# A change to a kernel

A Trainium2 kernel in raw Bass for eight cores. Each change is traced through the code before it is run; then its result is given, and at the end why.

## The inputs

From the reference program:

~~~python
kernel_name = 'mk_prb_d1_jaxref_1024_6a1c0f'
def setup_inputs(seed: int = 0):
    np.random.seed(seed)
    _w = jnp.asarray
    def _L0_attn_setup():
        import math
        import jax, jax.numpy as jnp
        import numpy as np
        H = 16
        def get_alibi_slopes(n):
            def pow2_slopes(n):
                start = 2 ** (-2 ** (-(math.log2(n) - 3)))
                return [start * start ** i for i in range(n)]
            if math.log2(n).is_integer():
                return pow2_slopes(n)
            c = 2 ** math.floor(math.log2(n))
            return pow2_slopes(c) + get_alibi_slopes(2 * c)[0::2][:n - c]
        def alibi_bias(num_heads, L, dtype=jnp.float32):
            slopes = jnp.asarray(get_alibi_slopes(num_heads), dtype=dtype)
            pos = jnp.arange(L)
            rel = (pos[None, :] - pos[:, None]).astype(dtype)
            bias = slopes[:, None, None] * rel[None, :, :]
            causal = pos[None, :] <= pos[:, None]
            return jnp.where(causal[None, :, :], bias, -jnp.inf)
        key = jax.random.key(seed)
        ks = jax.random.split(key, 4)
        D = 1024
        B, L = (2, 2048)
        s_in = 1.0 / math.sqrt(D)
        return {'x': jax.random.normal(ks[0], (B, L, D), dtype=jnp.float32), 'w_in': jax.random.normal(ks[1], (D, 3 * D), dtype=jnp.float32) * s_in, 'b_in': jnp.zeros((3 * D,), dtype=jnp.float32), 'w_out': jax.random.normal(ks[2], (D, D), dtype=jnp.float32) * s_in, 'b_out': jnp.zeros((D,), dtype=jnp.float32)}
    _L0_attn_in = _L0_attn_setup()
    def _L0_ffn_setup():
        import jax, jax.numpy as jnp
        import numpy as np
        HIDDEN = 1024
        INNER = 4096
        def _weight_quant(w):
            scale = 1.0 / jnp.clip(jnp.mean(jnp.abs(w)), 1e-05)
            wq = jnp.clip(jnp.round(w * scale), -1.0, 1.0) / scale
            return w + jax.lax.stop_gradient(wq - w)
        def _act_quant(x):
            scale = 127.0 / jnp.clip(jnp.max(jnp.abs(x), axis=-1, keepdims=True), 1e-05)
            xq = jnp.clip(jnp.round(x * scale), -128.0, 127.0) / scale
            return x + jax.lax.stop_gradient(xq - x)
        def _bitlinear(x, w):
            return jnp.einsum('bsi,oi->bso', _act_quant(x), _weight_quant(w))
        key = jax.random.key(seed)
        k0, k1, k2, k3 = jax.random.split(key, 4)
        x = jax.random.normal(k0, (4, 2048, HIDDEN), dtype=jnp.float32)
        w_gate = jax.random.normal(k1, (INNER, HIDDEN), dtype=jnp.float32) / np.sqrt(HIDDEN)
        w_up = jax.random.normal(k2, (INNER, HIDDEN), dtype=jnp.float32) / np.sqrt(HIDDEN)
        w_down = jax.random.normal(k3, (HIDDEN, INNER), dtype=jnp.float32) / np.sqrt(INNER)
        return {'x': x, 'w_gate': w_gate, 'w_up': w_up, 'w_down': w_down}
    _L0_ffn_in = _L0_ffn_setup()
    _d = {
        "L0_attn_x": _L0_attn_in["x"],
        "L0_attn_w_in": _L0_attn_in["w_in"],
        "L0_attn_b_in": _L0_attn_in["b_in"],
        "L0_attn_w_out": _L0_attn_in["w_out"],
        "L0_attn_b_out": _L0_attn_in["b_out"],
        "L0_ffn_w_gate": _L0_ffn_in["w_gate"],
        "L0_ffn_w_up": _L0_ffn_in["w_up"],
        "L0_ffn_w_down": _L0_ffn_in["w_down"],
    }
    _x0 = _d["L0_attn_x"]
    _d["L0_attn_x"] = jax.random.normal(jax.random.fold_in(jax.random.key(seed), 1), (8, 2048, 1024), dtype=_x0.dtype)
    del _x0
    return _d
~~~

## The kernel

This version passes the check below. Parts that the changes do not touch are left out, as marked.

~~~python
import contextlib
import numpy as np
import ml_dtypes
import concourse.bass as bass
import concourse.mybir as mybir
from concourse.bass_utils import run_bass_kernel_spmd
BFNP = ml_dtypes.bfloat16
F32 = mybir.dt.float32
BF16 = mybir.dt.bfloat16
F8 = mybir.dt.float8e4
AF = mybir.ActivationFunctionType
ALU = mybir.AluOpType
AX = mybir.AxisListType
L, D, H, DH, INNER = 2048, 1024, 16, 64, 4096
NT, ND, NO = L // 128, D // 128, INNER // 128
NB = 6
LAG = 12
MAGIC = float(np.float32(1.5 * 2 ** 23))
EPS = 1e-5
SLOPES = [2.0 ** (-(h + 1) * 0.5) for h in range(H)]
GWH = [128, 256, 256, 512, 512] + [512] * 11
WTH = [127.0 + 45.0 / s for s in SLOPES]
SBANK = {0: (2, 3), 1: (4, 5)}
SEQ = [0, 7, 1, 6, 2, 5, 3, 4]
def head(s, loc):
    return 2 * SEQ[s] + loc
PBANK = (6, 7)
def attn_plan(h, qh):
    gw, W = GWH[h], WTH[h]
    steps = []
    for j in (2 * qh, 2 * qh + 1):
        for ki in range(4 * j + 4):
            k0 = 128 * ki
            exps, mask = [], None
            for qg0 in range(512 * j, 512 * j + 512, gw):
                if qg0 + gw > k0 and qg0 - k0 <= W:
                    exps.append((max(qg0, k0), qg0 + gw, qg0 - k0))
                    if k0 >= qg0:
# ... lines 39 to 47 left out
PLAN = {(h, qh): attn_plan(h, qh) for h in range(H) for qh in range(2)}
EB_COLS = {}
# ... lines 50 to 54 left out
N_EB = len(EB_COLS)
LN_ABS = 16
def chunk_order():
    order = [("abs", 0, r) for r in range(32)]
    for c in range(32):
        order += [("code", 0, c), ("abs", 1, c)]
    order += [("code", 1, c) for c in range(32)]
    order += [("abs", 2, r) for r in range(32)]
    order += [("code", 2, c) for c in range(32)]
    return order
CHUNKS = chunk_order()
CHUNK_N = {chunk: n for n, chunk in enumerate(CHUNKS)}
N_ATTN = CHUNK_N[("abs", 2, 0)]
def attn_units():
    groups = [[("abs", 0, r)] for r in range(LN_ABS, 32)]
    groups += [[("mean", 0)]]
    groups += [[("code", 0, c), ("abs", 1, c)] for c in range(32)]
    groups += [[("mean", 1)]]
    groups += [[("code", 1, c)] for c in range(32)]
    return groups
def attn_order():
# ... lines 76 to 81 left out
    def proj(s):
        nonlocal projs
        order.append(("proj", s, projs // 2, projs % 2))
        projs += 1
    def pv(s, qh, key):
        for loc in range(2):
            if key in PLAN[(head(s, loc), qh)]:
                order.append(("pv", s, qh, loc) + key)
        for loc in range(2):
            st = PLAN[(head(s, loc), qh)].get(key)
            if st is not None and st["last"]:
                if key[0] % 2 == 0:
                    while norm and norm[0][1][1] <= 2 * s + qh - 2:
                        order.append(norm.pop(0)[1])
                order.append(("evac", s, loc, key[0]))
    def spent(s, qh, key):
        us = 0.35
        for loc in range(2):
            st = PLAN[(head(s, loc), qh)].get(key)
            if st is not None:
                us += sum(0.17 + 0.00083 * (q1 - q0) for q0, q1, _ in st["exps"])
        return us
    for s in range(8):
# ... lines 105 to 107 left out
        for qh in range(2):
            keys = keyss[(s, qh)]
            for si, key in enumerate(keys):
# ... lines 111 to 114 left out
                now += spent(s, qh, key)
                while s < 7 and projs < (16 * done) // total:
                    proj(s + 1)
                while norm and norm[0][0] <= now:
                    order.append(norm.pop(0)[1])
                while unit < min(len(units), len(units) * step // (every - 12)):
                    if units[unit][0][0] == "mean" and projs % 2 == 1:
                        proj(s + 1)
                    order.extend(units[unit])
# ... lines 124 to 137 left out
ORDER = attn_order()
# ... lines 139 to 156 left out
AT = step_counts()
def make_consts():
    kl = np.arange(128, dtype=np.float64)
    eb = np.zeros((128, N_EB), dtype=np.float32)
    for (h, delta), c in EB_COLS.items():
        eb[:, c] = (SLOPES[h] * (kl - delta - GWH[h] / 2)).astype(np.float32)
    m01 = (np.arange(128)[:, None] <= np.arange(128)[None, :]).astype(BFNP)
    return eb, m01, np.eye(128).astype(BFNP)
class Sig:
    def __init__(self, sem):
        self.sem = sem
        self.n = 0
    def inc(self, ins, by=1):
        ins.then_inc(self.sem, by)
        self.n += by
    def settled(self, e):
        e.wait_ge(self.sem, self.n)
class Kernel:
# ... lines 175 to 206 left out
    def memory(self):
        nc = self.nc
        ar = nc.alloc_sbuf_tensor("ar", [128, 106144], BF16)
        def b(off, cols, parts=128):
            return ar[0:parts, off:off + cols]
        def f(off, cols, parts=128):
            return ar[0:parts, off:off + 2 * cols].bitcast(F32)
# ... lines 214 to 235 left out
        A = (o + 2560 + 15) // 16 * 16
        X = A + 16384
        V = X + 16384
        WO = V + 16640
        QK = WO + 8192
        WK = QK + 8192
        PB = WK + 4096
        OU = PB + 3072
        RB = OU + 8192
        WB = RB + 4096
        WS = WB + 2048 * NB
# ... lines 247 to 249 left out
        self.junk = b(WS + 4096, 1024)
        self.wv = b(A, 8192)
        self.xt = [f(A + 8192 + 2048 * i, 1024) for i in range(4)]
        self.xn = [f(OU + 2048 * i, 1024) for i in range(2)]
        self.ident = b(PB, 128)
        self.xb = [b(RB + 1024 * i, 1024) for i in range(2)]
        self.nb = [b(RB + 2048 + 1024 * i, 1024) for i in range(2)]
        self.xnfm = b(X, 16384)
        self.afm = [b(A + 2048 * c, 2048) for c in range(ND)]
        self.wo = b(WO, 8192)
        self.v_sb = b(V, NT * 1040)
        self.q_fm = [b(QK + 4096 * i, 2048) for i in range(2)]
        self.k_fm = [b(QK + 2048 + 4096 * i, 2048) for i in range(2)]
        self.wqk = [b(WK + 2048 * i, 2048) for i in range(2)]
        self.p_sb = [[b(PB + 1536 * l + 512 * i, 512) for i in range(3)] for l in range(2)]
        self.o_un = [f(OU + 4096 * l, 2048, 65) for l in range(2)]
        self.rbc = [f(RB + 2048 * l, 1024, 64) for l in range(2)]
        self.oacc = [f(QK + 2048 * i, 1024) for i in range(4)]
        self.mg = b(X, 16384)
        self.mu = b(V, 16384)
        self.md = b(A, 16384)
        self.h2 = [f(WO, 4096), f(QK, 4096)]
        self.n2b = [b(WK + 2048 * i, 2048) for i in range(2)]
        self.nT = [b(PB + 1024 * i, 1024) for i in range(3)]
        self.n2T = [b(OU + 4096 * i, 4096) for i in range(2)]
        self.acc = [f(WB + 2048 * i, 1024) for i in range(2)]
        self.xr = [f(WB + 8192 + 2048 * i, 1024) for i in range(2)]
        self.ys = [f(WB + 4096 + 2048 * i, 1024) for i in range(2)]
        self.P = [nc.alloc_psum_tensor(f"pb{i}", [128, 512], F32) for i in range(8)]
    def signals(self):
        def sems(names):
            return {n: self.stack.enter_context(self.nc.semaphore(n)) for n in names.split()}
        self.d = sems("d_const d_bqk d_bias d_wv d_wo d_wqk0 d_wqk1 d_x0 d_x1 d_x2 d_x3 d_id d_n0 d_n1 "
                      "d_w0 d_w1 d_w2 d_w3 d_w4 d_w5 d_code0 d_code1 d_code2 d_code3 d_sums0 d_sums1 d_rec d_rbc d_mgT d_muT d_mdT "
                      "d_acc0 d_acc1 d_acc2 d_acc3 d_nT0 d_nT1 d_nT2 d_n2s0 d_n2s1 d_n2T0 d_n2T1 "
                      "d_res0 d_res1 d_y0 d_y1")
        self.pe = sems("pe_xT pe_v pe_qk pe_score pe_pv pe_wsum pe_wbc pe_out pe_gate pe_up pe_down")
        self.act = sems("act_sqrt act_xn act_y act_vout act_exp act_abs act_out act_silu")
        self.dve = sems("dve_own dve_xT dve_var dve_rstd dve_amax dve_qs dve_nb dve_qk dve_mask dve_evac dve_recip dve_norm "
                        "dve_wsum dve_wrec dve_wsv dve_code dve_out dve_dq dve_h dve_n2b dve_y")
        self.gp = sems("gp_xb")
    def chunk_read(self, e, n):
        kind, w, i = CHUNKS[n]
        if kind == "abs":
            e.wait_ge(self.act["act_abs"], 32 * w + i + 1)
        else:
            e.wait_ge(self.dve["dve_code"], 32 * w + i + 1)
    def chunk_landed(self, e, n):
        e.wait_ge(self.d["d_w%d" % (n % NB)], 16 * (n // NB + 1))
    def sync(self, e):
        self.loaded = self.stored = 0
        xv = self.x.rearrange("(t p) d -> t p d", p=128)
        e.dma_start(out=self.ident, in_=self.c_id[:]).then_inc(self.d["d_id"], 16)
        for t in range(4):
            e.dma_start(out=self.xt[t], in_=xv[t]).then_inc(self.d["d_x%d" % t], 16)
        e.dma_start(out=self.eb, in_=self.c_eb[:]).then_inc(self.d["d_const"], 16)
        e.dma_start(out=self.m01, in_=self.c_m01[:]).then_inc(self.d["d_const"], 16)
        for t in range(NT):
            if 2 <= t < NT - 2:
                e.wait_ge(self.dve["dve_nb"], t - 1)
                e.dma_start(out=self.xt[(t + 2) % 4], in_=xv[t + 2]).then_inc(self.d["d_x%d" % ((t + 2) % 4)], 16)
            self.sp_loads(e, min(t + 1, LN_ABS))
        self.sp_loads(e, N_ATTN)
        e.wait_ge(self.pe["pe_qk"], 64)
        self.sp_codes_stored(e, 64)
        e.dma_start(out=self.mg.rearrange("p (c t) -> p c t", c=4),
                    in_=self.s_mg.rearrange("t (c p) -> t c p", c=4), transpose=True).then_inc(self.d["d_mgT"], 16)
        self.sp_loads(e, N_ATTN + NB)
        e.wait_ge(self.pe["pe_pv"], self.N_PV)
        e.dma_start(out=self.mu.rearrange("p (c t) -> p c t", c=4),
                    in_=self.s_mu.rearrange("t (c p) -> t c p", c=4), transpose=True).then_inc(self.d["d_muT"], 16)
        e.wait_ge(self.d["d_n0"], 16 * 8)
        e.wait_ge(self.d["d_n1"], 16 * 8)
        for t in range(3):
            self.sp_nT(e, t)
        av = self.s_acc.rearrange("(t p) d -> t p d", p=128)
        for t in range(NT + LAG - 1):
            if t < 3:
                self.sp_loads(e, N_ATTN + 8 * (t + 2))
            elif t < 11:
                self.sp_loads(e, N_ATTN + 32 + 4 * (t - 2))
            if t + 3 < NT:
                self.sp_nT(e, t + 3)
            if t in (5, 7, 9, 11):
                k = (t - 5) // 2
                if k == 0:
                    e.wait_ge(self.pe["pe_out"], 32)
                self.sp_codes_stored(e, 64 + 8 * (k + 1))
                e.dma_start(out=self.md.rearrange("p (c t) -> p c t", c=16)[:, 4 * k:4 * k + 4, :],
                            in_=self.s_md[:, 512 * k:512 * k + 512].rearrange("t (c p) -> t c p", c=4),
                            transpose=True).then_inc(self.d["d_mdT"], 16)
            s = t - LAG + 1
            if s >= 0:
                par = s % 2
                e.wait_ge(self.d["d_n2s0"], 16 * (s + 1))
                e.wait_ge(self.d["d_n2s1"], 16 * (s + 1))
                if s >= 2:
                    e.wait_ge(self.pe["pe_down"], 2 * (s - 1))
                e.dma_start(out=self.n2T[par].rearrange("p (c t) -> p c t", c=NO),
                            in_=self.s_n2[128 * s:128 * s + 128, :].rearrange("t (c p) -> t c p", c=NO),
                            transpose=True).then_inc(self.d["d_n2T%d" % par], 16)
                if s < 2:
                    e.wait_ge(self.dve["dve_code"], 96)
                    for i in range(4):
                        e.wait_ge(self.d["d_acc%d" % i], 16 * 4)
                else:
                    e.wait_ge(self.dve["dve_y"], 2 * (s - 1))
                e.dma_start(out=self.acc[par], in_=av[s]).then_inc(self.d["d_res%d" % par], 16)
                e.dma_start(out=self.xr[par], in_=xv[s]).then_inc(self.d["d_res%d" % par], 16)
    def sp_loads(self, e, upto):
        for n in range(self.loaded, upto):
            if n >= NB:
                self.chunk_read(e, n - NB)
                kind, w, c = CHUNKS[n - NB]
                if kind == "code":
                    self.sp_codes(e, 32 * w + c + 1)
            _, w, c = CHUNKS[n]
            src = self.wsrc[w][c] if w < 2 else self.wsrc[w][c // 8, c % 8]
            e.dma_start(out=self.wqb[n % NB], in_=src).then_inc(self.d["d_w%d" % (n % NB)], 16)
        self.loaded = upto
    def sp_codes(self, e, upto):
        for done in range(self.stored, upto):
            w, c = divmod(done, 32)
            e.wait_ge(self.dve["dve_code"], done + 1)
            e.dma_start(out=self.wdst[w][c] if w < 2 else self.wdst[w][c // 8, c % 8],
                        in_=self.wqm[done % 4]).then_inc(self.d["d_code%d" % (done % 4)], 16)
        self.stored = max(self.stored, upto)
    def sp_codes_stored(self, e, n):
        self.sp_codes(e, n)
        for i in range(4):
            e.wait_ge(self.d["d_code%d" % i], 4 * n)
    def sp_nT(self, e, t):
        if t >= 3:
            e.wait_ge(self.pe["pe_up"], 8 * (t - 2))
        e.dma_start(out=self.nT[t % 3].rearrange("p (c t) -> p c t", c=ND),
                    in_=self.s_n[128 * t:128 * t + 128, :].rearrange("t (c p) -> t c p", c=ND),
                    transpose=True).then_inc(self.d["d_nT%d" % (t % 3)], 16)
    def tensor(self, e):
        e.wait_ge(self.d["d_id"], 16)
        e.wait_ge(self.dve["dve_own"], 1)
        self.pe_xT(e, 0)
        e.wait_ge(self.d["d_bias"], 32)
        for t in range(NT):
            if t + 1 < NT:
                self.pe_xT(e, t + 1)
            e.wait_ge(self.dve["dve_xT"], t + 1)
            for half in range(2):
                k = 2 * t + half
                if t == 0:
                    e.wait_ge(self.d["d_wv"], 16 * (half + 1))
                if k >= 4:
                    e.wait_ge(self.act["act_vout"], k - 3)
                for c in range(ND):
                    e.matmul(self.P[k % 4][:], self.xnfm[:, 2048 * c + 128 * t:2048 * c + 128 * t + 128],
                             self.wv[:, 1024 * c + 512 * half:1024 * c + 512 * half + 512],
                             start=(c == 0), stop=False)
                e.matmul(self.P[k % 4][:], self.ones_row, self.bv_row[0:1, 512 * half:512 * half + 512],
                         start=False, stop=True).then_inc(self.pe["pe_v"], 1)
            if t % 4 == 3:
                for half in range(4):
                    self.pe_proj(e, 0, t // 2 - 1 + half // 2, half % 2)
        e.wait_ge(self.act["act_vout"], 2 * NT)
        e.wait_ge(self.d["d_const"], 32)
        for ev in ORDER:
            if ev[0] == "proj":
                self.pe_proj(e, *ev[1:])
            elif ev[0] == "score":
                self.pe_score(e, ev[1:])
            elif ev[0] == "pv":
                self.pe_pv(e, ev[1:])
            elif ev[0] == "mean":
                self.pe_mean(e, ev[1])
        e.wait_ge(self.d["d_wo"], 16)
        e.wait_ge(self.act["act_exp"], self.N_EXP)
        for t in range(NT):
            if t % 8 == 0:
                e.wait_ge(self.dve["dve_norm"], 30 if t == 0 else 32)
            for half in range(2):
                k = 2 * t + half
                if t >= 2:
                    e.wait_ge((self.act["act_out"], self.dve["dve_out"])[half], t - 1)
                for c in range(ND):
                    e.matmul(self.P[2 + k % 4][:], self.afm[c][:, 128 * t:128 * t + 128],
                             self.wo[:, 1024 * c + 512 * half:1024 * c + 512 * half + 512],
                             start=(c == 0), stop=False)
                e.matmul(self.P[2 + k % 4][:], self.ones_row, self.bo_row[0:1, 512 * half:512 * half + 512],
                         start=False, stop=True).then_inc(self.pe["pe_out"], 1)
        mg = self.mg.bitcast(F8).rearrange("p (c t o) -> p c o t", c=4, o=2)
        mu = self.mu.bitcast(F8).rearrange("p (c t o) -> p c o t", c=4, o=2)
        md = self.md.bitcast(F8).rearrange("p (c t o) -> p c o t", c=16, o=2)
        for t in range(NT + LAG):
            if t < NT:
                e.wait_ge(self.d["d_nT%d" % (t % 3)], 16 * (t // 3 + 1))
                for codes, sem, landed in ((mg, "pe_gate", "d_mgT"), (mu, "pe_up", "d_muT")):
                    if t == 0:
                        e.wait_ge(self.d[landed], 16)
                    for oc in range(8):
                        g = 16 * t + oc + (0 if sem == "pe_gate" else 8)
                        self.pe_ring(e, g)
                        for c in range(ND):
                            ins = e.matmul(self.P[g % 6][:], self.nT[t % 3][:, 128 * c:128 * c + 128],
                                           codes[:, c // 2, c % 2, 512 * oc:512 * oc + 512],
                                           start=(c == 0), stop=(c == ND - 1))
                        ins.then_inc(self.pe[sem], 1)
                        if t == 4 and sem == "pe_gate" and oc == 0:
                            self.pe_sum(e, 2)
                        if t == 4 and sem == "pe_gate" and oc == 6:
                            self.pe_bcast(e, 2)
            s = t - LAG
            if s >= 0:
                if s == 0:
                    e.wait_ge(self.d["d_mdT"], 64)
                    e.wait_ge(self.dve["dve_wsv"], 3)
                e.wait_ge(self.d["d_n2T%d" % (s % 2)], 16 * (s // 2 + 1))
                for half in range(2):
                    if s >= 1:
                        e.wait_ge(self.dve["dve_y"], 2 * s - 1 + half)
                    for c in range(NO):
                        ins = e.matmul(self.P[6 + half][:], self.n2T[s % 2][:, 128 * c:128 * c + 128],
                                       md[:, c // 2, c % 2, 512 * half:512 * half + 512],
                                       start=(c == 0), stop=(c == NO - 1))
                    ins.then_inc(self.pe["pe_down"], 1)
    def pe_xT(self, e, t):
        e.wait_ge(self.gp["gp_xb"], t + 1)
        if t >= 2:
            e.wait_ge(self.dve["dve_xT"], t - 1)
        bank = self.P[4 + t % 2][:].bitcast(BF16)
        for c in range(ND):
            ins = e.transpose(bank[:, 128 * c:128 * c + 128], self.xb[t % 2][:, 128 * c:128 * c + 128], self.ident)
        ins.then_inc(self.pe["pe_xT"], 1)
    def pe_ring(self, e, g):
        if g < 6:
            e.wait_ge(self.act["act_out"], NT)
            e.wait_ge(self.dve["dve_out"], NT)
            return
        t, i = divmod(g - 6, 16)
        if i < 8:
            e.wait_ge(self.act["act_silu"], 8 * t + i + 1)
        else:
            e.wait_ge(self.dve["dve_h"], 8 * t + i - 7)
    def pe_sum(self, e, w):
        e.wait_ge(self.dve["dve_wsum"], w + 1)
        e.matmul(self.P[7][0:1, 0:1], self.accs[:, 32:33], self.ones_col, start=True, stop=True).then_inc(self.pe["pe_wsum"], 1)
    def pe_bcast(self, e, w):
        e.wait_ge(self.dve["dve_wrec"], w + 1)
        e.matmul(self.P[7][0:128, 2:4], self.ones_row128[0:1, :], self.accs[0:1, 33:35],
                 start=True, stop=True).then_inc(self.pe["pe_wbc"], 1)
    def pe_mean(self, e, w):
        e.wait_ge(self.dve["dve_qk"], self.qk_before[w])
        self.pe_sum(e, w)
        self.pe_bcast(e, w)
    def pe_proj(self, e, hp, k, half):
        g = 8 * hp + k
        tc, qk = divmod(k, 2)
        if half == 0:
            if k == 0:
                e.wait_ge(self.d["d_wqk%d" % (hp % 2)], 32 * (hp // 2 + 1))
            if g >= 2:
                e.wait_ge(self.dve["dve_qk"], g - 1)
            if qk == 1 and self.wbc_before.get((hp, k), 0):
                e.wait_ge(self.dve["dve_wsv"], self.wbc_before[(hp, k)])
        for c in range(4 * half, 4 * half + 4):
            ins = e.matmul(self.P[PBANK[qk]][:], self.wqk[hp % 2][:, 1024 * qk + 128 * c:1024 * qk + 128 * c + 128],
                           self.xnfm[:, 2048 * c + 512 * tc:2048 * c + 512 * tc + 512],
                           start=(c == 0), stop=(c == ND - 1))
        if half == 1:
            ins.then_inc(self.pe["pe_qk"], 1)
    def pe_score(self, e, key):
        hp, qh, loc, j, ki = key
        st = PLAN[(head(hp, loc), qh)][(j, ki)]
        at = AT[key]
        if j == 0 and ki == 0:
            e.wait_ge(self.dve["dve_qk"], 8 * hp + 8)
        if self.exp_of_bank[key]:
            e.wait_ge(self.act["act_exp"], self.exp_of_bank[key])
        a, z = st["wlo"], st["whi"]
        e.matmul(self.P[at["bank"]][0:128, 0:z - a],
                 self.k_fm[hp % 2][64 * loc:64 * loc + 64, 128 * ki:128 * ki + 128],
                 self.q_fm[hp % 2][64 * loc:64 * loc + 64, a:z],
                 start=True, stop=True, tile_position=(64 * loc, 0)).then_inc(self.pe["pe_score"], 1)
    def pe_pv(self, e, key):
        hp, qh, loc, j, ki = key
        st = PLAN[(head(hp, loc), qh)][(j, ki)]
        at = AT[key]
        e.wait_ge(self.act["act_exp"], at["exp"])
        if at["mask"]:
            e.wait_ge(self.dve["dve_mask"], at["mask"])
        if st["first"] and self.evac_of_bank[key]:
            e.wait_ge(self.dve["dve_evac"], self.evac_of_bank[key])
        h = head(hp, loc)
        a, z = st["wlo"] - 512 * j, st["whi"] - 512 * j
        e.matmul(self.P[loc][0:65, a:z], self.v_sb[:, 1040 * ki + 65 * h:1040 * ki + 65 * h + 65],
                 self.p_sb[loc][at["ring"]][:, a:z], start=st["first"], stop=st["last"],
                 skip_group_check=True).then_inc(self.pe["pe_pv"], 1)
    def scalar(self, e):
        e.wait_ge(self.dve["dve_own"], 1)
        for i in range(NT + 3):
            if i < NT:
                e.wait_ge(self.dve["dve_var"], i + 1)
                e.activation(out=self.rstd[:, i:i + 1], in_=self.var[:, i:i + 1], func=AF.Sqrt).then_inc(self.act["act_sqrt"], 1)
            if 1 <= i <= NT:
                t = i - 1
                e.wait_ge(self.dve["dve_qs"], t + 1)
                e.wait_ge(self.act["act_xn"], t + 1)
                e.activation(out=self.xt[t % 4], in_=self.xn[t % 2], func=AF.Identity,
                             scale=self.qs[:, t:t + 1], bias=self.magic).then_inc(self.act["act_y"], 1)
            if i >= 3:
                t = i - 3
                for half in range(2):
                    k = 2 * t + half
                    o = 1040 * t + 520 * half
                    e.wait_ge(self.pe["pe_v"], k + 1)
                    e.copy(out=self.v_sb[:, o:o + 520].rearrange("p (h d) -> p h d", d=65)[:, :, 0:64],
                           in_=self.P[k % 4][:].rearrange("p (h d) -> p h d", d=64)).then_inc(self.act["act_vout"], 1)
            if i < NT:
                e.wait_ge(self.dve["dve_rstd"], i + 1)
                if i >= 2:
                    e.wait_ge(self.dve["dve_amax"], i - 1)
                    e.wait_ge(self.gp["gp_xb"], i - 1)
                    e.wait_ge(self.act["act_y"], i - 1)
                e.activation(out=self.xn[i % 2], in_=self.xt[i % 4], func=AF.Identity,
                             scale=self.rstd[:, i:i + 1], bias=self.shift[:, i:i + 1]).then_inc(self.act["act_xn"], 1)
            if 1 <= i <= LN_ABS:
                self.act_abs(e, 0, i - 1)
        for ev in ORDER:
            if ev[0] == "score":
                self.act_exp(e, ev[1:])
            elif ev[0] == "abs":
                self.act_abs(e, ev[1], ev[2])
        e.wait_ge(self.pe["pe_score"], self.N_EXP)
        av = self.s_acc.rearrange("(t p) d -> t p d", p=128)
        for t in range(NT + 1):
            if t < NT:
                if t >= 4:
                    e.wait_ge(self.d["d_acc%d" % (t % 4)], 16 * (t // 4))
                e.wait_ge(self.pe["pe_out"], 2 * t + 1)
                e.copy(out=self.oacc[t % 4][:, 0:512], in_=self.P[2 + 2 * (t % 2)][:]).then_inc(self.act["act_out"], 1)
            if t > 0:
                e.wait_ge(self.act["act_out"], t)
                e.wait_ge(self.dve["dve_out"], t)
                e.dma_start(out=av[t - 1], in_=self.oacc[(t - 1) % 4]).then_inc(self.d["d_acc%d" % ((t - 1) % 4)], 16)
        e.wait_ge(self.dve["dve_dq"], 1)
        for t in range(NT):
            if t == 1:
                for i in range(4):
                    e.wait_ge(self.d["d_acc%d" % i], 16 * 4)
            if t >= 2:
                e.wait_ge(self.dve["dve_n2b"], 2 * (t - 1))
            for oc in range(8):
                e.wait_ge(self.pe["pe_gate"], 8 * t + oc + 1)
                e.activation(out=self.h2[t % 2][:, 512 * oc:512 * oc + 512], in_=self.P[(16 * t + oc) % 6][:], func=AF.Silu,
                             scale=self.dqg[:, t:t + 1]).then_inc(self.act["act_silu"], 1)
                if t < 4:
                    self.act_abs(e, 2, 8 * t + oc)
    def act_abs(self, e, w, r):
        n = CHUNK_N[("abs", w, r)]
        self.chunk_landed(e, n)
        if r == 0 and w > 0:
            e.wait_ge(self.dve["dve_wsum"], w)
        if w + r > 0:
            e.wait_ge(self.act["act_abs"], 32 * w + r)
        e.activation(out=self.junk, in_=self.wqb[n % NB], func=AF.Abs,
                     accum_out=self.accs[:, r:r + 1]).then_inc(self.act["act_abs"], 1)
    def act_exp(self, e, key):
        hp, qh, loc, j, ki = key
        st = PLAN[(head(hp, loc), qh)][(j, ki)]
        at = AT[key]
        h = head(hp, loc)
        e.wait_ge(self.pe["pe_score"], at["score"])
        if self.pv_of_buffer[key]:
            e.wait_ge(self.pe["pe_pv"], self.pv_of_buffer[key])
        for q0, q1, delta in st["exps"]:
            col = EB_COLS[(h, delta)]
            ins = e.activation(out=self.p_sb[loc][at["ring"]][:, q0 - 512 * j:q1 - 512 * j],
                               in_=self.P[at["bank"]][0:128, q0 - st["wlo"]:q1 - st["wlo"]],
                               func=AF.Exp, bias=self.eb[:, col:col + 1])
        ins.then_inc(self.act["act_exp"], 1)
    def vector(self, e):
        own = self.own = Sig(self.dve["dve_own"])
        e.memset(self.magic, MAGIC)
        e.memset(self.qscale, 0.125)
        e.memset(self.ones_col, 1.0)
        e.memset(self.ones_row128, 1.0)
        e.memset(self.v_sb.rearrange("p (h d) -> p h d", d=65)[:, :, 64:65], 1.0)
        own.inc(e.memset(self.ones_row, 1.0))
        for i in range(NT + 2):
            if i < NT:
                self.dve_stats(e, i)
            if 1 <= i <= NT:
                self.dve_amax(e, i - 1)
            if i < NT:
                self.dve_rstd(e, i)
            if 1 <= i <= NT:
                t = i - 1
                e.wait_ge(self.pe["pe_xT"], t + 1)
                e.tensor_copy(out=self.xnfm.rearrange("p (c t) -> p c t", c=ND)[:, :, 128 * t:128 * t + 128],
                              in_=self.P[4 + t % 2][:].bitcast(BF16).rearrange("p (c t) -> p c t", c=ND)).then_inc(self.dve["dve_xT"], 1)
            if i >= 2:
                t = i - 2
                e.wait_ge(self.act["act_y"], t + 1)
                if t >= 2:
                    e.wait_ge(self.d["d_n%d" % (t % 2)], 16 * (t // 2))
                e.tensor_scalar(out=self.nb[t % 2].rearrange("t (c o p) -> t c o p", c=4, o=2),
                                in0=self.xt[t % 4].rearrange("t (c p o) -> t c o p", c=4, o=2), scalar1=MAGIC, scalar2=None,
                                op0=ALU.subtract).then_inc(self.dve["dve_nb"], 1)
            if i == 5:
                e.wait_ge(self.d["d_bqk"], 32)
                own.inc(e.tensor_scalar_mul(out=self.b_qk[:, 0:8], in0=self.b_qk[:, 0:8], scalar1=0.125))
                own.settled(e)
            if i >= 6 and i % 4 == 2:
                self.dve_qk(e, 0, i // 2 - 3)
                self.dve_qk(e, 0, i // 2 - 2)
        self.dve_qk(e, 0, 6)
        self.dve_qk(e, 0, 7)
        for ev in ORDER:
            if ev[0] == "score":
                self.dve_mask(e, ev[1:])
            elif ev[0] == "proj":
                if ev[3] == 1:
                    self.dve_qk(e, ev[1], ev[2])
            elif ev[0] == "evac":
                _, hp, loc, j = ev
                e.wait_ge(self.pe["pe_pv"], self.pv_of_evac[ev])
                i = 2 * hp + j // 2
                if i >= 2:
                    e.wait_ge(self.dve["dve_norm"], 2 * (i - 1))
                e.tensor_copy(out=self.o_un[loc][:, 512 * j:512 * j + 512],
                              in_=self.P[loc][0:65, :]).then_inc(self.dve["dve_evac"], 1)
            elif ev[0] == "nrec":
                self.dve_nrec(e, ev[1])
            elif ev[0] == "nmul":
                self.dve_nmul(e, ev[1], ev[2])
            elif ev[0] == "mean":
                self.dve_sum(e, ev[1])
                self.dve_mean(e, ev[1])
            elif ev[0] == "code":
                self.dve_code(e, ev[1], ev[2])
        for t in range(NT):
            if t >= 4:
                e.wait_ge(self.d["d_acc%d" % (t % 4)], 16 * (t // 4))
            e.wait_ge(self.pe["pe_out"], 2 * t + 2)
            e.tensor_copy(out=self.oacc[t % 4][:, 512:1024], in_=self.P[3 + 2 * (t % 2)][:]).then_inc(self.dve["dve_out"], 1)
            if t == 1:
                self.dve_nrec(e, 15)
            if t in (5, 6):
                self.dve_nmul(e, 15, t - 5)
        own.inc(e.tensor_scalar(out=self.dqg, in0=self.dq1, scalar1=self.mav[0], scalar2=None, op0=ALU.mult))
        own.inc(e.tensor_scalar(out=self.dqu, in0=self.dq1, scalar1=self.mav[1], scalar2=None, op0=ALU.mult))
        own.settled(e)
        e.memset(self.st, 0.0).then_inc(self.dve["dve_dq"], 1)
        for t in range(NT + LAG):
            if t < NT:
                self.dve_up(e, t)
                if t == 3:
                    self.dve_sum(e, 2)
                self.dve_quant(e, t)
                if t == 3:
                    self.dve_mean(e, 2)
            if t >= LAG:
                self.dve_y(e, t - LAG)
    def dve_nrec(self, e, i):
        e.wait_ge(self.d["d_sums%d" % (i % 2)], 32 * (i // 2 + 1))
        e.reciprocal(out=self.sums[i % 2], in_=self.sums[i % 2]).then_inc(self.dve["dve_recip"], 1)
    def dve_nmul(self, e, i, loc):
        c0 = 1024 * (i % 2)
        e.wait_ge(self.d["d_rbc"], 32 * (i + 1))
        e.wait_ge(self.dve["dve_evac"], 4 * (i + 1))
        e.tensor_tensor(out=self.afm[SEQ[i // 2]][64 * loc:64 * loc + 64, c0:c0 + 1024], in0=self.o_un[loc][0:64, c0:c0 + 1024],
                        in1=self.rbc[loc], op=ALU.mult).then_inc(self.dve["dve_norm"], 1)
    def dve_stats(self, e, t):
        own = self.own
        e.wait_ge(self.d["d_x%d" % (t % 4)], 16 * (t // 4 + 1))
        for i in range(2):
            own.inc(e.bn_stats(out=self.bst[:, 6 * i:6 * i + 6], in_=self.xt[t % 4][:, 512 * i:512 * i + 512]))
        own.settled(e)
        own.inc(e.bn_aggr(out=self.mv, in_=self.bst))
        own.settled(e)
        e.tensor_scalar(out=self.var[:, t:t + 1], in0=self.mv[:, 1:2], scalar1=EPS, scalar2=None,
                        op0=ALU.add).then_inc(self.dve["dve_var"], 1)
    def dve_rstd(self, e, t):
        own, a, v = self.own, self.ln, self.var[:, t:t + 1]
        rs = self.rstd[:, t:t + 1]
        e.wait_ge(self.act["act_sqrt"], t + 1)
        own.inc(e.reciprocal(out=rs, in_=rs))
        own.settled(e)
        own.inc(e.scalar_tensor_tensor(out=a, in0=rs, scalar=v, in1=rs, op0=ALU.mult, op1=ALU.mult))
        own.settled(e)
        own.inc(e.tensor_scalar(out=a, in0=a, scalar1=-0.5, scalar2=1.5, op0=ALU.mult, op1=ALU.add))
        own.settled(e)
        own.inc(e.tensor_tensor(out=rs, in0=rs, in1=a, op=ALU.mult))
        own.settled(e)
        e.scalar_tensor_tensor(out=self.shift[:, t:t + 1], in0=self.mv[:, 0:1], scalar=-1.0, in1=rs,
                               op0=ALU.mult, op1=ALU.mult).then_inc(self.dve["dve_rstd"], 1)
    def dve_amax(self, e, t):
        own = self.own
        amax, qs = self.amax[:, t:t + 1], self.qs[:, t:t + 1]
        e.wait_ge(self.act["act_xn"], t + 1)
        e.reduce_max(out=amax, in_=self.xn[t % 2], axis=AX.X, apply_absolute_value=True).then_inc(self.dve["dve_amax"], 1)
        e.wait_ge(self.dve["dve_amax"], t + 1)
        own.inc(e.tensor_scalar_max(out=amax, in0=amax, scalar1=1e-5))
        own.settled(e)
        own.inc(e.tensor_scalar_mul(out=self.dq1[:, t:t + 1], in0=amax, scalar1=1.0 / 127.0))
        own.inc(e.reciprocal(out=qs, in_=amax))
        own.settled(e)
        e.tensor_scalar_mul(out=qs, in0=qs, scalar1=127.0).then_inc(self.dve["dve_qs"], 1)
    def dve_up(self, e, t):
        hs = self.h2[t % 2]
        for oc in range(8):
            e.wait_ge(self.pe["pe_up"], 8 * t + oc + 1)
            e.wait_ge(self.act["act_silu"], 8 * t + oc + 1)
            e.scalar_tensor_tensor(out=hs[:, 512 * oc:512 * oc + 512], in0=self.P[(16 * t + 8 + oc) % 6][:],
                                   scalar=self.dqu[:, t:t + 1], in1=hs[:, 512 * oc:512 * oc + 512],
                                   op0=ALU.mult, op1=ALU.mult).then_inc(self.dve["dve_h"], 1)
            if 4 <= t < 12 and oc % 2 == 1:
                self.dve_code(e, 2, 4 * (t - 4) + oc // 2)
    def dve_quant(self, e, t):
        own, hs = self.own, self.h2[t % 2]
        s = self.st[:, 2 + t % 2:3 + t % 2]
        e.wait_ge(self.dve["dve_h"], 8 * t + 8)
        own.inc(e.reduce_max(out=s, in_=hs, axis=AX.X, apply_absolute_value=True))
        own.settled(e)
        own.inc(e.tensor_scalar_max(out=s, in0=s, scalar1=1e-5))
        own.settled(e)
        own.inc(e.tensor_scalar_mul(out=self.dq2[:, t:t + 1], in0=s, scalar1=1.0 / 127.0))
        own.inc(e.reciprocal(out=s, in_=s))
        own.settled(e)
        own.inc(e.tensor_scalar_mul(out=s, in0=s, scalar1=127.0))
        own.settled(e)
        own.inc(e.tensor_scalar(out=hs, in0=hs, scalar1=s, scalar2=MAGIC, op0=ALU.mult, op1=ALU.add))
        own.settled(e)
        for hf in range(2):
            if t >= 1:
                e.wait_ge(self.d["d_n2s%d" % hf], 16 * t)
            e.tensor_scalar(out=self.n2b[hf].rearrange("t (c o p) -> t c o p", c=8, o=2),
                            in0=hs[:, 2048 * hf:2048 * hf + 2048].rearrange("t (c p o) -> t c o p", c=8, o=2),
                            scalar1=MAGIC, scalar2=None, op0=ALU.subtract).then_inc(self.dve["dve_n2b"], 1)
    def dve_y(self, e, s):
        own, par = self.own, s % 2
        own.inc(e.tensor_scalar(out=self.ddq[:, s:s + 1], in0=self.dq2[:, s:s + 1], scalar1=self.mav[2], scalar2=None, op0=ALU.mult))
        own.settled(e)
        e.wait_ge(self.d["d_res%d" % par], 32 * (s // 2 + 1))
        own.inc(e.tensor_tensor(out=self.acc[par], in0=self.acc[par], in1=self.xr[par], op=ALU.add))
        own.settled(e)
        if s >= 2:
            e.wait_ge(self.d["d_y%d" % par], 16 * (s // 2))
        for half in range(2):
            e.wait_ge(self.pe["pe_down"], 2 * s + half + 1)
            e.scalar_tensor_tensor(out=self.ys[par][:, 512 * half:512 * half + 512], in0=self.P[6 + half][:],
                                   scalar=self.ddq[:, s:s + 1], in1=self.acc[par][:, 512 * half:512 * half + 512],
                                   op0=ALU.mult, op1=ALU.add).then_inc(self.dve["dve_y"], 1)
    def dve_sum(self, e, w):
        a = self.accs
        e.wait_ge(self.act["act_abs"], 32 * (w + 1))
        e.reduce_sum(out=a[:, 32:33], in_=a[:, 0:32], axis=AX.X).then_inc(self.dve["dve_wsum"], 1)
    def dve_mean(self, e, w):
        own, a = self.own, self.accs
        e.wait_ge(self.pe["pe_wsum"], w + 1)
        own.inc(e.tensor_scalar_mul(out=a[0:1, 33:34], in0=self.P[7][0:1, 0:1], scalar1=1.0 / (4096.0 * 1024)))
        own.settled(e)
        own.inc(e.tensor_scalar_max(out=a[0:1, 33:34], in0=a[0:1, 33:34], scalar1=1e-5))
        own.settled(e)
        e.reciprocal(out=a[0:1, 34:35], in_=a[0:1, 33:34]).then_inc(self.dve["dve_wrec"], 1)
        e.wait_ge(self.pe["pe_wbc"], w + 1)
        e.tensor_copy(out=self.mav[w], in_=self.P[7][0:128, 2:3])
        e.tensor_copy(out=self.wsv[w], in_=self.P[7][0:128, 3:4]).then_inc(self.dve["dve_wsv"], 1)
        e.wait_ge(self.dve["dve_wsv"], w + 1)
    def dve_code(self, e, w, c):
        own, n, done = self.own, CHUNK_N[("code", w, c)], 32 * w + c
        self.chunk_landed(e, n)
        if done:
            e.wait_ge(self.dve["dve_code"], done)
        own.inc(e.tensor_scalar(out=self.wqs[0], in0=self.wqb[n % NB], scalar1=self.wsv[w], scalar2=0.5, op0=ALU.mult, op1=ALU.is_gt))
        own.inc(e.tensor_scalar(out=self.wqs[1], in0=self.wqb[n % NB], scalar1=self.wsv[w], scalar2=-0.5, op0=ALU.mult, op1=ALU.is_lt))
        own.settled(e)
        if done >= 4:
            e.wait_ge(self.d["d_code%d" % (done % 4)], 16 * (done // 4))
        e.tensor_tensor(out=self.wqm[done % 4].bitcast(F8), in0=self.wqs[0], in1=self.wqs[1],
                        op=ALU.subtract, saturate=False).then_inc(self.dve["dve_code"], 1)
    def dve_mask(self, e, key):
        hp, qh, loc, j, ki = key
        st = PLAN[(head(hp, loc), qh)][(j, ki)]
        at = AT[key]
        if not at["mask"]:
            return
        pbuf = self.p_sb[loc][at["ring"]]
        e.wait_ge(self.act["act_exp"], at["exp"])
        m = st["mask"] - 512 * j
        e.tensor_tensor(out=pbuf[:, m:m + 128], in0=pbuf[:, m:m + 128], in1=self.m01,
                        op=ALU.mult).then_inc(self.dve["dve_mask"], 1)
    def dve_qk(self, e, hp, k):
        tc, qk = divmod(k, 2)
        par = hp % 2
        e.wait_ge(self.pe["pe_qk"], 8 * hp + k + 1)
        bank, bias = self.P[PBANK[qk]], self.b_qk[:, 8 * qk + SEQ[hp]:8 * qk + SEQ[hp] + 1]
        if qk == 0:
            e.tensor_scalar(out=self.q_fm[par][:, 512 * tc:512 * tc + 512], in0=bank[:], scalar1=self.qscale,
                            scalar2=bias, op0=ALU.mult, op1=ALU.add).then_inc(self.dve["dve_qk"], 1)
        else:
            e.tensor_scalar(out=self.k_fm[par][:, 512 * tc:512 * tc + 512], in0=bank[:], scalar1=bias,
                            scalar2=None, op0=ALU.add).then_inc(self.dve["dve_qk"], 1)
    def gpsimd(self, e):
        for half in range(2):
# ... lines 852 to 860 left out
        for i in range(NT + 2):
            if i < NT:
                e.wait_ge(self.act["act_xn"], i + 1)
                if i >= 2:
                    e.wait_ge(self.pe["pe_xT"], i - 1)
                e.tensor_copy(out=self.xb[i % 2], in_=self.xn[i % 2]).then_inc(self.gp["gp_xb"], 1)
            if i >= 2:
# ... lines 868 to 902 left out
    def gp_nrec(self, e, i):
        e.wait_ge(self.dve["dve_recip"], i + 1)
        e.dma_start(out=self.s_rec[i].rearrange("l (p f) -> p l f", f=8),
                    in_=self.sums[i % 2].rearrange("p (l f) -> p l f", l=2)).then_inc(self.d["d_rec"], 16)
    def gp_nbc(self, e, i):
        e.wait_ge(self.d["d_rec"], 16 * (i + 1))
        if i > 0:
            e.wait_ge(self.dve["dve_norm"], 2 * i)
        for loc in range(2):
            e.dma_start(out=self.rbc[loc],
                        in_=self.s_rec[i, loc][None, :].broadcast_to([64, 1024])).then_inc(self.d["d_rbc"], 16)
    def gp_wqk(self, e, s):
        if s >= 2:
            e.wait_ge(self.pe["pe_qk"], 8 * (s - 1))
        for qk in range(2):
            c0 = D * qk + 128 * SEQ[s]
            e.dma_start(out=self.wqk[s % 2][:, 1024 * qk:1024 * qk + 1024].rearrange("p (c f) -> p c f", f=128),
                        in_=self.w_in[:, c0:c0 + 128].rearrange("(c p) f -> p c f", p=128)).then_inc(self.d["d_wqk%d" % (s % 2)], 16)
# ... lines 921 to 950 left out
    def build(self):
        self.counts()
        with self.stack:
            with self.nc.Block() as block:
                block.sync(self.sync)
                block.tensor(self.tensor)
                block.vector(self.vector)
                block.scalar(self.scalar)
                block.gpsimd(self.gpsimd)
        return self.nc
BUILT = {}
def program():
    if "nc" not in BUILT:
        BUILT["nc"] = Kernel().build()
    return BUILT["nc"]
# ... lines 966 to 981 left out
~~~

## The check

Each version is built for the chip and then run in the instruction-level simulator with its race detector on. The run must end, and the outputs must be finite and agree with the reference within bounds. A version can fail by a data race, a semaphore race, a deadlock, NaN or inf, wrong values, a read of memory that it has not written, or a refusal by the build. The simulator fills memory that was never written with NaN and refuses most reads of bytes that still belong to an earlier tile.

## Change 1, to the kernel above

~~~diff
--- before.py
+++ after.py
@@ -387,11 +387,12 @@
     def tensor(self, e):
         e.wait_ge(self.d["d_id"], 16)
         e.wait_ge(self.dve["dve_own"], 1)
-        self.pe_xT(e, 0)
+        for t in range(3):
+            self.pe_xT(e, t)
         e.wait_ge(self.d["d_bias"], 32)
         for t in range(NT):
-            if t + 1 < NT:
-                self.pe_xT(e, t + 1)
+            if t + 3 < NT:
+                self.pe_xT(e, t + 3)
             e.wait_ge(self.dve["dve_xT"], t + 1)
             for half in range(2):
                 k = 2 * t + half
@@ -543,7 +544,7 @@
                  skip_group_check=True).then_inc(self.pe["pe_pv"], 1)
     def scalar(self, e):
         e.wait_ge(self.dve["dve_own"], 1)
-        for i in range(NT + 3):
+        for i in range(NT + 5):
             if i < NT:
                 e.wait_ge(self.dve["dve_var"], i + 1)
                 e.activation(out=self.rstd[:, i:i + 1], in_=self.var[:, i:i + 1], func=AF.Sqrt).then_inc(self.act["act_sqrt"], 1)
@@ -553,8 +554,8 @@
                 e.wait_ge(self.act["act_xn"], t + 1)
                 e.activation(out=self.xt[t % 4], in_=self.xn[t % 2], func=AF.Identity,
                              scale=self.qs[:, t:t + 1], bias=self.magic).then_inc(self.act["act_y"], 1)
-            if i >= 3:
-                t = i - 3
+            if i >= 5:
+                t = i - 5
                 for half in range(2):
                     k = 2 * t + half
                     o = 1040 * t + 520 * half
@@ -569,8 +570,8 @@
                     e.wait_ge(self.act["act_y"], i - 1)
                 e.activation(out=self.xn[i % 2], in_=self.xt[i % 4], func=AF.Identity,
                              scale=self.rstd[:, i:i + 1], bias=self.shift[:, i:i + 1]).then_inc(self.act["act_xn"], 1)
-            if 1 <= i <= LN_ABS:
-                self.act_abs(e, 0, i - 1)
+            if 3 <= i < LN_ABS + 3:
+                self.act_abs(e, 0, i - 3)
         for ev in ORDER:
             if ev[0] == "score":
                 self.act_exp(e, ev[1:])
@@ -656,9 +657,9 @@
                 e.wait_ge(self.d["d_bqk"], 32)
                 own.inc(e.tensor_scalar_mul(out=self.b_qk[:, 0:8], in0=self.b_qk[:, 0:8], scalar1=0.125))
                 own.settled(e)
-            if i >= 6 and i % 4 == 2:
+            if i >= 9 and i % 4 == 1:
+                self.dve_qk(e, 0, i // 2 - 4)
                 self.dve_qk(e, 0, i // 2 - 3)
-                self.dve_qk(e, 0, i // 2 - 2)
         self.dve_qk(e, 0, 6)
         self.dve_qk(e, 0, 7)
         for ev in ORDER:
~~~

### Trace

1. The diff, hunk by hunk.
 - `tensor`: the prologue calls `pe_xT` for tiles 0, 1, 2, and loop trip t calls `pe_xT(t + 3)` instead of `pe_xT(t + 1)`. It touches `xb[0..1]`, banks 4 and 5, `gp_xb`, `dve_xT`, `pe_xT`.
 - `scalar` bound: `NT + 3` becomes `NT + 5`.
 - `scalar` V evacuation: tile i-5 instead of i-3. It touches banks 0 to 3, `v_sb`, `act_vout`.
 - `scalar` abs: row i-3 on trips 3 to 18 instead of i-1. It touches `wqb`, `junk`, `accs`, `act_abs`.
 - `vector`: the first projections are drained at i = 9, 13, 17 instead of 6, 10, 14. It touches banks 6 and 7, `q_fm[0]`, `k_fm[0]`, `dve_qk`.

2. Transposes and banks 4/5. Does running three tiles ahead overwrite a bank that Vector has not copied? `pe_xT` has `if t >= 2: e.wait_ge(self.dve["dve_xT"], t - 1)`. Tile 2 goes to bank 4 and waits for 1, the copy of tile 0 in bank 4. Tile 3, bank 5, waits for 2 (tile 1). Tile 9, bank 5, waits for 8, so tile 7 is copied. Tile 15, bank 5, waits for 14, so tile 13 is copied. The lookahead is bounded by the wait inside the callee, so two banks suffice.

3. The `xb` ring. GpSimd writes `xb[i % 2]` after `e.wait_ge(self.pe["pe_xT"], i - 1)`: for i = 2 that is 1, the transpose of tile 0. PE waits `gp_xb >= t + 1` before reading. Both directions are guarded whatever the lookahead. Tile coverage: the prologue gives 0 to 2, trips 0 to 12 give 3 to 15, and trips 13 to 15 give none. All 16 tiles occur once and in order, so the counts of `pe_xT` keep their meaning.

4. Does V read `xnfm` before it is written? Trip t still has `e.wait_ge(self.dve["dve_xT"], t + 1)` before its matmuls, and the projection at t = 3 reads tiles 0 to 3 after `dve_xT >= 4`. At t = 15 it reads tiles 12 to 15 after 16. Closed.

5. V banks. V half k uses `P[k % 4]` and waits `act_vout >= k - 3` for k >= 4. k = 4 waits for 1 (half 0, bank 0); k = 31 waits for 28 (half 27, bank 3). Evacuation on Scalar now runs trips 5 to 20, tiles 0 to 15, within `range(NT + 5)`, whose last i is 20. All 32 increments of `act_vout` happen, which PE needs at `2 * NT`. Each copy waits `pe_v >= k + 1`.

6. The abs rows. `3 <= i < LN_ABS + 3` gives i = 3..18, rows 0..15, all inside the loop; `attn_units` continues at row 16, so none is repeated or missed. Chunk r is loaded by SP at its trip r. For chunk 6 SP waits `act_abs >= 1`, row 0, now at Scalar trip 3. Could SP then hold back an `xt` load that Scalar needs first? At SP trip t the load of `xt(t + 2)` stands behind chunk t-1, which needs row t-7, done at Scalar trip t-4. For t = 13, `xt(15)` stands behind chunk 12, which needs row 6, Scalar trip 9. Scalar trip 9 needs statistics of tile 9 only. No cycle arises, and SP's `d_w` waits keep a one-load-per-slot order.

7. Deadlock among PE, Scalar and Vector at start. PE now requires tile 2 before V of tile 0. Tile 2 needs `gp_xb` 3, which needs `act_xn` 3, Scalar trip 2; no V copy stands before that. It also needs `dve_xT` 1, Vector trip 1, which needs `pe_xT` 1 only. Trip 0 of PE needs tile 3: `gp_xb` 4, Scalar trip 3, again before the first V copy at trip 5, and `dve_xT` 2 at Vector trip 2. V of tile 0 then runs.

8. A middle trip. Scalar trip 9 evacuates tile 4 before `xn(9)`. V(4) stands on PE after transpose 7, which needs `act_xn` 8 (Scalar trip 7) and `dve_xT` 6 (Vector trip 6), plus `act_vout` 6 (k = 9), tile 2, at Scalar trip 7. All of these precede trip 9. In general, copy of tile i-5 needs transpose i-2, whose source is from Scalar trip i-2. The shift to i-5 is what fits the lookahead: with i-3, trip i would have needed transpose i, whose source `xn(i)` is written later in that same trip.

9. The projections. Vector trip 9 drains k = 0, 1; trip 13 drains 2, 3 (13 // 2 = 6); trip 17 drains 4, 5; two calls after the loop drain 6, 7. The loop ends at i = 17, so trip 17 exists. PE issues k = 0, 1 after V(3), 2, 3 after V(7), 4, 5 after V(11), 6, 7 after V(15). Suspicion: does PE at t = 7 wait for `dve_qk` 1 and 2 while Vector trip 9 waits for PE past that point? Vector trip 9 copies tile 8, transposed at PE trip 5, before the projections at t = 7. Its `dve_rstd(9)` needs Scalar trip 9's sqrt, thus Scalar trip 8 with V tile 3, also earlier. It then needs `pe_qk` 2, from t = 3. No cycle.

10. The later pairs. PE at t = 11 needs `dve_qk` 3 and 4, Vector trip 13; that trip needs transpose 12 (PE trip 9), V tile 7 at Scalar trip 12, and `pe_qk` 4 from t = 7. PE at t = 15 needs `dve_qk` 5 and 6, Vector trip 17; that needs `act_y` 16 (Scalar trip 16, after V tile 10 at trip 15) and `pe_qk` 6 from t = 11. All precede. Keeping the old trip 6 would have been different: the drain would have been earlier than PE's progress; the new trips leave room. Bank 6 is rewritten at k = 2 only after `dve_qk >= 1`, and bank 7 at k = 3 after 2.

11. Bias scaling and other tiles. `b_qk` is scaled and settled at trip 5, before the first drain at 9. `xt` reload waits `dve_nb`, unchanged; `xn[i % 2]` is rewritten after amax, `gp_xb` and `act_y` of i-2, unchanged. The scores reuse banks 2 to 5 after `act_vout` 32 and after all `dve_xT`. `ident` shares bytes with `p_sb[0][0]`, but exps wait for a `pe_score` behind all transposes, and the Trainium skill's TensorE page states that matmuls complete in program order.

12. GpSimd's loop is partly left out; its printed waits, `act_xn` and `pe_xT`, fit. Whether an unseen line there waits on `act_vout` or `act_abs` cannot be told.

13. Weighing. No fault appears. The riskiest new access is the transpose of tile t+3 into bank 4 or 5, closed by `e.wait_ge(self.dve["dve_xT"], t - 1)`; the riskiest order is Scalar's V copy before `xn(i)`, closed by the shift to i-5. The forecast is a pass.

Verdict before the run: it passes the check (chance of passing: 90 in 100).

### Result

The version passed the check. It also gave the right result on a Trainium2 chip.

## Why change 1 passed

A near version deadlocked:

~~~text
DeadlockException: Deadlock detected!
simulate(): machine quiescent with 5 timeline(s) still parked — deadlock:
  Core 0: ACT waits for PE, PE waits for PL, PL waits for ACT.
  Core 0: ACT is stuck at I-11037 (EventSemaphore, just before kernel.py:563): pe_v (Sem147) is 0 and must be >= 1. PE I-878 (Matmult, kernel.py:407) would add 1, but comes 20 instructions after I-858, where PE is stuck; 31 more instructions would add to it.
  Core 0: PE is stuck at I-858 (EventSemaphore, just before kernel.py:479): gp_xb (Sem186) is 3 and must be >= 4. PL I-13422 (TensorCopy, kernel.py:867) would add 1, but comes 2 instructions after I-13420, where PL is stuck; 12 more instructions would add to it.
[cut]
~~~

From that version to this one:

~~~diff
--- before.py
+++ after.py
@@ -545,5 +545,5 @@
     def scalar(self, e):
         e.wait_ge(self.dve["dve_own"], 1)
-        for i in range(NT + 3):
+        for i in range(NT + 5):
             if i < NT:
                 e.wait_ge(self.dve["dve_var"], i + 1)
@@ -555,6 +555,6 @@
                 e.activation(out=self.xt[t % 4], in_=self.xn[t % 2], func=AF.Identity,
                              scale=self.qs[:, t:t + 1], bias=self.magic).then_inc(self.act["act_y"], 1)
-            if i >= 3:
-                t = i - 3
+            if i >= 5:
+                t = i - 5
                 for half in range(2):
                     k = 2 * t + half
@@ -571,6 +571,6 @@
                 e.activation(out=self.xn[i % 2], in_=self.xt[i % 4], func=AF.Identity,
                              scale=self.rstd[:, i:i + 1], bias=self.shift[:, i:i + 1]).then_inc(self.act["act_xn"], 1)
-            if 1 <= i <= LN_ABS:
-                self.act_abs(e, 0, i - 1)
+            if 3 <= i < LN_ABS + 3:
+                self.act_abs(e, 0, i - 3)
         for ev in ORDER:
             if ev[0] == "score":
@@ -658,7 +658,7 @@
                 own.inc(e.tensor_scalar_mul(out=self.b_qk[:, 0:8], in0=self.b_qk[:, 0:8], scalar1=0.125))
                 own.settled(e)
-            if i >= 6 and i % 4 == 2:
+            if i >= 9 and i % 4 == 1:
+                self.dve_qk(e, 0, i // 2 - 4)
                 self.dve_qk(e, 0, i // 2 - 3)
-                self.dve_qk(e, 0, i // 2 - 2)
         self.dve_qk(e, 0, 6)
         self.dve_qk(e, 0, 7)
~~~

The weak point is Scalar's order within a trip. Scalar evacuates V before it writes `xn[i % 2]`, and PE now issues `self.pe_xT(e, t + 3)` before the V matmuls of tile t. V of tile t therefore stands behind transpose t+3, whose source comes from Scalar trip t+3.

The change sets `t = i - 5`, so the copy on trip i needs transpose i-2, whose source was written two trips earlier. `range(NT + 5)` keeps the last copy, tile 15, on trip 20, so `act_vout` still reaches 32.

The near version kept `t = i - 3`. On trip 3 it waited for V of tile 0 before issuing `xn(3)`. The message shows the ring: ACT is stuck with `pe_v` 0 needing 1, and PE I-878, which would add it, comes 20 instructions after I-858. PE is stuck there with `gp_xb` 3 needing 4, the transpose of tile 3. GpSimd's I-13422 would add that. The message says PL waits for ACT and is stuck at I-13420, two instructions before that copy. The two waits printed before the copy are `act_xn` and then `pe_xT`, so I-13420 is the `act_xn` wait and the missing `xn(3)` closes the ring.

The deciding rule comes from the code and the message: each queue is in program order, so no wait may stand before the instruction that indirectly feeds it. Banks 4 and 5 stay safe through `e.wait_ge(self.dve["dve_xT"], t - 1)`.

The trace in hindsight. The forecast was right. Step 8 decided it, naming exactly the cycle that the near version shows.

Step 6, "SP's `d_w` waits", is false: `sp_loads` waits through `chunk_read`, on `act_abs` or `dve_code`. Its "statistics of tile 9 only" is false: Scalar trip 9 also waits for `dve_qs` 9, `pe_v` 9 and 10, and chunk 6.

Step 7, "needs `pe_xT` 1 only", is false: Vector trip 1 first waits for `d_x1` 16, `act_xn` 1 and `act_sqrt` 2.

Step 10, "earlier than PE's progress", is false as a hazard: the old trip 6 drain needs transpose 6, hence `dve_xT` 5 from Vector trip 5, and `xn(6)`, whose `dve_rstd` precedes the drain; no cycle, not run.

Step 12 leaves GpSimd's unseen lines open; the pass settles them for the simulator, and one chip run gave the right result.

To carry over. When one engine's lookahead is deepened, recompute for every other engine in the loop which trip produces the input now standing ahead of the result it waits for, and where its consuming stage stands before the instruction that feeds it, move that stage behind it, for instance past that trip, loop bound included.
